# A change to a kernel

A Trainium2 kernel in Tile. Each change is traced through the code before it is run; then its result is given, and at the end why.

## The inputs

From the reference program:

~~~python
kernel_name = 'mk_sandwich_d1_jaxref_r2_48c96b'
~~~

The reference program's inputs, by name, type and shape:

~~~text
L0_attn_r: float32 [8, 2048, 512]
L0_attn_B_re: float32 [64]
L0_attn_B_im: float32 [64]
L0_attn_C_re: float32 [512, 64]
L0_attn_C_im: float32 [512, 64]
L0_attn_P_re: float32 [64]
L0_attn_P_im: float32 [64]
L0_attn_Q_re: float32 [64]
L0_attn_Q_im: float32 [64]
L0_attn_diag_re: float32 [64]
L0_attn_diag_im: float32 [64]
L0_attn_step: float32 [1]
L0_attn_D: float32 [1]
L0_ffn_wf: float32 [512, 512]
L0_ffn_uf: float32 [512, 512]
L0_ffn_bf: float32 [512]
L0_ffn_wi: float32 [512, 512]
L0_ffn_ui: float32 [512, 512]
L0_ffn_bi: float32 [512]
L0_ffn_wc: float32 [512, 512]
L0_ffn_uc: float32 [512, 512]
L0_ffn_bc: float32 [512]
L0_ffn_wo: float32 [512, 512]
L0_ffn_uo: float32 [512, 512]
L0_ffn_bo: float32 [512]
L0_ffn_in_c: float32 [512]
~~~

## The kernel

This version passes the check below. Parts that the changes do not touch are left out, as marked.

~~~python
import math
from contextlib import ExitStack
import numpy as np
import concourse.bass as bass
import concourse.tile as tile
from concourse import mybir
from concourse._compat import with_exitstack
F16 = mybir.dt.float16
F32 = mybir.dt.float32
I32 = mybir.dt.int32
AF = mybir.ActivationFunctionType
ALU = mybir.AluOpType
AX = mybir.AxisListType
PSUM = bass.MemoryType.PSUM
DRAM = bass.MemoryType.DRAM
P = 128
L = 2048
H = 512
NB = 8
NS = 64
NJ = L // P
G = 32
NG = H // G
GB = G * NB
HS = 16
# ... lines 26 to 30 left out
KT = H // P
JF = 4
QC = 4
BP = 2 * P
NQB = NJ // QC
FA11, FA12, FN22, FS1, FS2, FS3, FS4 = range(7)
FB11, FB22, FB21, FT1, FT3, FT2, FT4 = range(7)
UX, UY, UV, UZ = range(4)
FIRST = (((FA11, FB11, UX), (FS2, FT2, UY)), ((FS1, FT1, UV), (FS3, FT3, UZ)))
THEN = ((FA12, FB21, UX), (FN22, FT4, UZ), (FS4, FB22, UV))
# ... lines 41 to 44 left out
def s4_gated_block(ctx, tc, a, dbg=None):
    nc = tc.nc
    V, S, T, Q = nc.vector, nc.scalar, nc.tensor, nc.gpsimd
    dma = nc.sync.dma_start
    const = ctx.enter_context(tc.tile_pool(name="const", bufs=1))
    dram = ctx.enter_context(tc.tile_pool(name="dram", bufs=1, space=DRAM))
    kpad = dram.tile([2, H // HS, 2 * P, HS], F16, name="kpad")
    y_d = dram.tile([NJ, P, H // HS, NB, HS], F32, name="y_d")
    x1_d = dram.tile([NJ, P, NB, H], F32, name="x1_d")
    z_d = dram.tile([NJ, P, NB, H], F32, name="z_d")
    u_d = dram.tile([NJ, P, H], F32, name="u_d")
    wf_d = dram.tile([7, P, 2, 7, 2, BP], F16, name="wf_d")
    uo_d = dram.tile([KT, P, 2, H], F16, name="uo_d")
    cst = const.tile([P, 2 * P + 3 * NJ + 2], F32, name="cst")
    dma(out=cst, in_=a["consts"])
# ... lines 60 to 69 left out
    dma(out=pcol, in_=a["pcol"])
    def col(i):
        return pcol[:, i : i + 1]
    at16 = kp.tile([P, 2, P], F16, name="at16")
    bm16 = kp.tile([P, 2, P], F16, name="bm16")
    aps = kp.tile([P, LEV + 1, 2, P], F16, name="aps")
    ch16 = kp.tile([P, 2, H], F16, name="ch16")
    unsc = const.tile([P, 1], F32, name="unsc")
    def split(hi, lo, src):
        S.activation(hi, src, AF.Copy)
        V.tensor_tensor(lo, src, hi, ALU.subtract)
    nhalf = const.tile([P, NB], F32, name="nhalf")
    V.memset(nhalf, -0.5)
    mu1 = kp.tile([P, NJ, NB], F32, name="mu1")
    rs1 = kp.tile([P, NJ, NB], F32, name="rs1")
    cb = kctx.enter_context(tc.tile_pool(name="cb", bufs=2))
    ectx, mctx, rctx, pctx = ExitStack(), ExitStack(), ExitStack(), ExitStack()
    ce = ectx.enter_context(tc.tile_pool(name="ce", bufs=1))
    cm = mctx.enter_context(tc.tile_pool(name="cm", bufs=1))
    cr = rctx.enter_context(tc.tile_pool(name="cr", bufs=2))
    xp = pctx.enter_context(tc.tile_pool(name="xs", bufs=2, side="right"))
    pm_ = kctx.enter_context(tc.tile_pool(name="pm", bufs=2, space=PSUM))
    with ExitStack() as sctx:
        sp = sctx.enter_context(tc.tile_pool(name="setup", bufs=1, side="right"))
        ps = sctx.enter_context(tc.tile_pool(name="setup_ps", bufs=2, space=PSUM))
        lamb = sp.tile([P, 2 * NS], F32, name="lamb")
        dma(out=lamb, in_=a["lamb"])
        prow = sp.tile([2, 3, 2, NS], F32, name="prow")
        dma(out=prow, in_=a["prow"])
        sg2 = sp.tile([2, 2], F32, name="sg2")
        dma(out=sg2, in_=a["sg2"])
# ... lines 101 to 103 left out
        craw, cs, kk = ck[:, 0], ck[:, 1], ck[:, 2]
        khz = cb.tile([P, 3, H], F16, name="khz", tag="t0", bufs=3)
        kh, zz = khz[:, 0:2], khz[0 : H // HS, 2]
        nc.scalar.dma_start(out=craw, in_=a["ct"])
        V.memset(zz, 0.0)
        for hl in range(2):
            nc.scalar.dma_start(out=kpad[hl, :, 0:P].rearrange("g (i t) h -> g i (t h)", i=4), in_=zz[:, None, :].to_broadcast([H // HS, 4, H]))
# ... lines 111 to 127 left out
        S.activation(dsq, dim, AF.Square)
        S.activation(dsr, dre, AF.Square)
# ... lines 130 to 143 left out
        for q in range(0, NQ, 4):
            ptr = ps.tile([P, 4, P], F32, name="ptr")
            for i in range(4):
                T.transpose(ptr[:, i, :], dcat[:, q + i].rearrange("p c n -> p (c n)"), ident)
            (S.copy if q % 8 else V.tensor_copy)(dT[:, q : q + 4, :], ptr)
        pk = ps.tile([P, NQ, 4], F32, name="pk", tag="ptr")
# ... lines 150 to 160 left out
        def cmul(out, x, y, n, tag):
            w = x.shape[-1]
            t1 = sp.tile([n, 2, w], F32, name="t1" + tag, tag=f"t1_{n}_{w}")
            t2 = sp.tile([n, 2, w], F32, name="t2" + tag, tag=f"t2_{n}_{w}")
            V.tensor_tensor(t1, x, y, ALU.mult)
            V.tensor_tensor(out[:, 0, :], t1[:, 0, :], t1[:, 1, :], ALU.subtract)
# ... lines 167 to 191 left out
        psum_s = ps.tile([8, 2 * NS], F32, name="psum_s", tag="ptr")
# ... lines 193 to 196 left out
        psw = ps.tile([P, P], F32, name="pt")
        for c in range(2):
            T.matmul(psw[:, 0:4], lhsT=s8[:, c].rearrange("p d n -> p (d n)"), rhs=ident[0:8, 4 * c : 4 * c + 4], start=(c == 0), stop=(c == 1))
        cf = sp.tile([P, 4], F32, name="cf")
        V.tensor_scalar(cf[:, 0:1], col(B1), 1.0 / L, None, ALU.mult)
        V.tensor_scalar(cf[:, 1:2], col(B2), sg, 1.0 / L, ALU.mult, ALU.mult)
        V.tensor_scalar(cf[:, 2:3], col(P1), -1.0 / L, None, ALU.mult)
        V.tensor_scalar(cf[:, 3:4], col(P2), nsg, 1.0 / L, ALU.mult, ALU.mult)
        wprod = sp.tile([P, 4], F32, name="wprod")
        V.tensor_tensor(wprod, psw[:, 0:4], cf, ALU.mult)
# ... lines 207 to 239 left out
        V.scalar_tensor_tensor(av[:, 0, :], dgp[:, 0, :], s1i[:, 0, :], tav[:, 0, :], ALU.mult, ALU.subtract)
# ... lines 241 to 258 left out
        pe = ps.tile([P, P], F32, name="pe")
        T.matmul(pe, lhsT=av.rearrange("p c n -> p (c n)"), rhs=bv.rearrange("p c n -> p (c n)"), start=True, stop=True)
        pt = ps.tile([P, P], F32, name="pt")
        T.matmul(pt, lhsT=bv.rearrange("p c n -> p (c n)"), rhs=av.rearrange("p c n -> p (c n)"), start=True, stop=True)
        V.scalar_tensor_tensor(e, ident, dge[:, 0, :], pe, ALU.mult, ALU.add)
        V.scalar_tensor_tensor(e, jmat, dge[:, 1, :], e, ALU.mult, ALU.add)
        V.scalar_tensor_tensor(etr, ident, dge[:, 0, :], pt, ALU.mult, ALU.add)
        V.scalar_tensor_tensor(etr, jmat, ndge, etr, ALU.mult, ALU.add)
        V.tensor_tensor(atr, etr, ident, ALU.add)
        def keep_a(lv, e):
            af = et("af")
            Q.tensor_tensor(af, e, ident, ALU.add)
            split(aps[:, lv, 0, :], aps[:, lv, 1, :], af)
        def double_v(lv, atr):
            n = 1 << lv
            pv = ps.tile([P, P], F32, name="pe")
# ... lines 275 to 277 left out
        for lv in range(1, LEV + 1):
            pe = ps.tile([P, P], F32, name="pe")
            T.matmul(pe, lhsT=atr, rhs=e, start=True, stop=True)
            pt = ps.tile([P, P], F32, name="pt")
            T.matmul(pt, lhsT=e, rhs=atr, start=True, stop=True)
            e2, etr2, atr2 = et("e"), et("etr"), sq16[:, lv]
            V.tensor_tensor(e2, pe, e, ALU.add)
            V.tensor_tensor(etr2, pt, etr, ALU.add)
# ... lines 286 to 288 left out
            atrs.append(atr)
            keep_a(lv, e)
        split(at16[:, 0, :], at16[:, 1, :], atr)
# ... lines 292 to 299 left out
        pm = ps.tile([P, P], F32, name="pt")
# ... lines 301 to 305 left out
        pm2 = ps.tile([P, P], F32, name="pe")
# ... lines 307 to 316 left out
        pb = ps.tile([P, P], F32, name="pt")
        T.transpose(pb, vs, ident)
        split(bm16[:, 0, :], bm16[:, 1, :], pb)
        V.tensor_scalar(cs, craw, nsg, SC, ALU.mult, ALU.mult)
        split(ch16[:, 0, :], ch16[:, 1, :], cs)
        pkk = ps.tile([P, H], F32, name="ptr")
        T.matmul(pkk, lhsT=vs, rhs=cs, start=True, stop=True)
# ... lines 324 to 327 left out
        split(kh[:, 0, :], kh[:, 1, :], kk)
        for hl in range(2):
            dma(out=kpad[hl, :, P : 2 * P].rearrange("g t h -> t g h"), in_=kh[:, hl, :].rearrange("p (g h) -> p g h", h=HS))
    WORDER = (0, 1, 2, 4, 5, 6, 3)
    wjob = {}
    def weight_pieces(w, i):
        sc = SW if w in (0, 1, 2, 3) else SW / 2
        def halves(dst, src, scale):
            S.activation(dst[0], src, AF.Copy, scale=scale)
            V.scalar_tensor_tensor(dst[1], src, scale, dst[0], ALU.mult, ALU.subtract)
        def load():
            wl = wjob[w, i] = FJ.tile([P, 2, H], F32, name="wl")
            dma(out=wl, in_=a["wt"][w].rearrange("(a k) p m -> p k a m", a=2)[:, i])
        def sums(part):
            wl = wjob[w, i]
            a11, a21, a12 = wl[:, 0, 0:BP], wl[:, 0, BP:], wl[:, 1, 0:BP]
            if part == 0:
                ws = wjob["s", w, i] = FJ.tile([P, 4, BP], F32, name="ws")
                V.tensor_tensor(ws[:, 0], a21, wl[:, 1, BP:], ALU.add)
                V.tensor_tensor(ws[:, 2], a11, a21, ALU.subtract)
            else:
                ws = wjob["s", w, i]
                V.tensor_tensor(ws[:, 1], ws[:, 0], a11, ALU.subtract)
                V.tensor_tensor(ws[:, 3], a12, ws[:, 1], ALU.subtract)
        def plain():
            wl = wjob.pop((w, i))
            wr = FJ.tile([P, 3, 2, BP], F16, name="wr")
            halves((wr[:, 0:2, 0], wr[:, 0:2, 1]), wl[:, :, 0:BP], sc)
            halves((wr[:, 2, 0], wr[:, 2, 1]), wl[:, 1, BP:], -sc)
            dma(out=wf_d[WORDER.index(w), :, i, 0:3], in_=wr)
        def summed():
            ws = wjob.pop(("s", w, i))
            wq = FJ.tile([P, 4, 2, BP], F16, name="wq")
            halves((wq[:, :, 0], wq[:, :, 1]), ws, sc)
            dma(out=wf_d[WORDER.index(w), :, i, 3:7], in_=wq)
        return load, lambda: sums(0), lambda: sums(1), plain, summed
    def out_pieces(i):
        def load():
            wl = wjob[7, i] = FJ.tile([P, 2, H], F32, name="wl")
            dma(out=wl, in_=a["wt"][7, 2 * i : 2 * i + 2].rearrange("k p m -> p k m"))
        def split_():
            wl = wjob.pop((7, i))
            wq = FJ.tile([P, 2, 2, H], F16, name="wq")
            S.activation(wq[:, :, 0], wl, AF.Copy, scale=SW / 2)
            V.scalar_tensor_tensor(wq[:, :, 1], wl, SW / 2, wq[:, :, 0], ALU.mult, ALU.subtract)
            dma(out=uo_d[2 * i : 2 * i + 2].rearrange("k p a m -> p k a m"), in_=wq)
        return load, lambda: None, lambda: None, lambda: None, split_
    def first_piece(gt, m):
        un = FJ.tile([P, H], F32, name="un")
        dma(out=un, in_=a["un"][gt, m])
        V.scalar_tensor_tensor(un, un, 1.0, c0r, ALU.mult, ALU.mult, accum_out=puc[:, gt, m : m + 1])
# ... lines 379 to 382 left out
    def lnstat(src, tag):
        n = len(src)
        st = FE.tile([P, n, 6], F32, name="st" + tag)
        mv = FE.tile([P, n, 2], F32, name="mv" + tag, bufs=2)
        rs = FE.tile([P, n], F32, name="rs" + tag, bufs=2)
        for i, v in enumerate(src):
            V.bn_stats(st[:, i], v)
        for i in range(n):
            V.bn_aggr(mv[:, i], st[:, i])
        V.tensor_scalar(rs, mv[:, :, 1], EPS, None, ALU.add)
        return n, mv, rs, tag
    def lnscale(s_, neg=True):
        n, mv, rs, tag = s_
        Q.tensor_tensor(rs, rs, nhalf[:, 0:n], ALU.pow)
        mu = mv[:, :, 0]
        if neg:
            mu = FE.tile([P, n], F32, name="nm" + tag, bufs=2)
            Q.tensor_tensor(mu, mv[:, :, 0], rs, ALU.mult)
            Q.tensor_scalar(mu, mu, -1.0, None, ALU.mult)
        return [(mu[:, i : i + 1], rs[:, i : i + 1]) for i in range(n)]
    xfs = {}
    def forms(q, t, i, xa, pt):
# ... lines 405 to 413 stand in the diff
            S.activation(b1[:, h], pt[h][:, 0:2], AF.Copy)
# ... lines 415 to 422 stand in the diff
        ya = early["y"] = [cb.tile([P, 2, H // HS, 2, HS], F32, name="ya", tag="m", bufs=4) for _ in range(2)]
        xa = cb.tile([P, 2, 2, H], F32, name="xra", tag="t0", bufs=3)
        xb = FJ.tile([P, 2, H], F32, name="xr", tag="wl"), FE.tile([P, 2, H], F32, name="xrb", tag="y")
        for cj in range(QC):
            early[cj] = ya[cj % 2][:, cj // 2], xb[cj // 2] if cj % 2 else xa[:, cj // 2]
        for cj in (0, 2, 1, 3):
            dma(out=early[cj][1], in_=a["r"][0:2, cj * P : (cj + 1) * P].rearrange("t p h -> p t h"))
            dma(out=early[cj][0][:, 0:SE], in_=y_d[cj, :, 0:SE, 0:2])
    def early_y(sl, y):
        v = y.rearrange("p (c b) h -> p c b h", b=NB)
        for i in range(2):
            Q.tensor_copy(early["y"][i][:, :, sl], v[:, i:QC:2, 0:2])
    def early_row(t, parts=(0, 1)):
        st = early.setdefault(("st", t), {})
        def stat(cj):
            y = early[cj][0]
            if t:
                st[cj] = lnstat([y[:, :, t]], "y")
            else:
                sa = st.pop((cj, "a"))
                mv = FE.tile([P, 1, 2], F32, name="mvy", bufs=2)
                rs = FE.tile([P, 1], F32, name="rsy", bufs=2)
# ... lines 445 to 449 left out
        def sum_(cj):
            y, xr = early[cj]
            m, rs = st[cj]
            if t:
                S.activation(y[:, :, t], y[:, :, t], AF.Identity, scale=rs, bias=m)
            else:
                V.tensor_scalar(y[:, :, t], y[:, :, t], m, rs, ALU.subtract, ALU.mult)
            xv = xr[:, t].rearrange("p (g h) -> p g h", h=HS)
            x1 = xr[:, t]
            if t and cj % 2 == 0:
                x1 = FJ.tile([P, H], F32, name="x1e", tag="ws" if cj else "wr")
            early["x1", cj] = x1
            Q.tensor_tensor(x1.rearrange("p (g h) -> p g h", h=HS), y[:, :, t], xv, ALU.add)
        def xstat(cj):
            st[cj] = lnscale(lnstat([early[cj][1][:, t]], "x"), False)[0]
        def xnorm(cj):
            if cj == 1:
                normed["o"] = FJ.tile([P, 2, H], F32, name="xa1", tag="wq")
            x = normed[cj] = normed["o"][:, cj // 2] if cj % 2 else FE.tile([P, H], F32, name="xa", bufs=2)
            V.tensor_scalar(x, early[cj][1][:, t], *st[cj], ALU.subtract, ALU.mult)
        order = [(stat, 0), (stat, 2), (sum_, 0), (stat, 1), (sum_, 2), (stat, 3), (sum_, 1)]
# ... lines 471 to 474 left out
        if 0 in parts and not t:
            for cj in (0, 2, 1, 3):
                sa = st[cj, "a"] = FE.tile([P, 2, 6], F32, name="sa", bufs=4)
                V.bn_stats(sa[:, 0], early[cj][0][:, 0:SE, t])
        if 1 in parts:
# ... lines 480 to 484 left out
    with ExitStack() as cctx:
        px = cctx.enter_context(tc.tile_pool(name="px", bufs=3, space=PSUM, reuse_waits="tile"))
        py = cctx.enter_context(tc.tile_pool(name="py", bufs=3, space=PSUM, reuse_waits="tile"))
        us, xs_, ms, t0s, xgs, pxs, pys, ys = ({} for _ in range(8))
        def stats(j):
            HB, nd = NB // 2, ND[j]
            mv = xp.tile([P, NB, 2], F32, name="mv")
            sm = xp.tile([P, 3, NB], F32, name="sm")
            ve = xp.tile([P, NB], F32, name="ve")
            st = xp.tile([P, NB, 6], F32, name="st")
            xh = []
            for i in range(2):
                tag = ("y", "xg", "y", "xg", "u2")[(2 * j + i) % 5]
                xh.append((cr if tag == "xg" else ce if tag == "u2" else cb).tile([P, HB, H], F32, name="xs", tag=tag, bufs=1 if tag == "u2" else 2))
# ... lines 499 to 503 left out
            na = NB - nd
            for b in range(na):
                jk = xp.tile([P, H], F16, name="jk", bufs=1)
                S.activation(jk, row(nd + b), AF.Copy, accum_out=sm[:, 0, b : b + 1])
            S.mul(sm[:, 1, 0:na], sm[:, 0, 0:na], -1.0 / H)
            for b in range(na):
                jk = xp.tile([P, H], F16, name="jk", bufs=1)
                S.activation(jk, row(nd + b), AF.Square, bias=sm[:, 1, b : b + 1], accum_out=sm[:, 2, b : b + 1])
# ... lines 512 to 516 left out
            xc = xp.tile([P, 2 * G, NB], F32, name="xc")
            for i in range(2):
                bs = slice(i * HB, (i + 1) * HB)
                Q.tensor_tensor(xc[:, :, bs].rearrange("p h b -> p b h"), xh[i][:, :, 0 : 2 * G], mu1[:, j, bs, None].to_broadcast([P, HB, 2 * G]), ALU.subtract)
            V.tensor_tensor(xc, xc, rs1[:, j, None, :].to_broadcast([P, 2 * G, NB]), ALU.mult)
            for g in range(2):
                xv = xc[:, g * G : (g + 1) * G]
                S.activation(us[g][:, j, 0], xv, AF.Copy)
                Q.tensor_tensor(us[g][:, j, 1], xv, us[g][:, j, 0], ALU.subtract)
        def load_x(g):
            us[g] = (cb, cr, ce)[g % 3].tile([P, NJ, 2, G, NB], F16, name="u", tag=f"u{g % 3}", bufs=1)
            for jq in range(NJ // JQ):
                xg = cr.tile([P, JQ, G, NB], F32, name="xg")
                dma(out=xg, in_=a["xr"][jq * JQ : (jq + 1) * JQ, :, g].rearrange("j p h b -> p j h b"))
                xgs[g, jq] = xg
        def norm_x(g, jp, part):
# ... lines 533 to 535 left out
            js = slice(j0, j0 + JP)
            u, xg = us[g], xgs[g, j0 // JQ][:, j0 % JQ : j0 % JQ + JP]
            bc = lambda m: m[:, js, None, :].to_broadcast([P, JP, G, NB])
            if part == 0:
                Q.tensor_tensor(xg, xg, bc(mu1), ALU.subtract)
            elif part == 1:
                V.tensor_tensor(xg, xg, bc(rs1), ALU.mult)
            elif part == 2:
                S.activation(u[:, js, 0], xg, AF.Copy)
            else:
                (V if g == 2 else Q).tensor_tensor(u[:, js, 1], xg, u[:, js, 0], ALU.subtract)
        def chain_in(g, j):
            if j == 0:
                xs_[g] = (ce, cb)[g % 2].tile([P, NJ - 1, 2, GB], F16, name="x", bufs=1)
# ... lines 550 to 556 left out
        def chain_lo(g, j):
# ... lines 558 to 560 left out
            split(x[:, j, 0, :], x[:, j, 1, :], pxt)
# ... lines 562 to 564 left out
        def load_taps(g):
            for sl in (2 * g, 2 * g + 1):
                t0 = cb.tile([P, 2, P, HS], F16, name="t0", bufs=3)
                base = kpad[:, sl, 1 : P + 1, :]
                tap = bass.AP(base.tensor, base.offset, [[HS, P], [2 * P * H, 2], [1, P * HS]])
                dma(out=t0.rearrange("p i t h -> p i (t h)"), in_=tap)
                t0s[sl] = t0
                m = cb.tile([P, 2, P, HS], F16, name="m", bufs=4)
                Q.tensor_copy(m[:, :, 0:4, :], mb[:, :, :, sl * HS : (sl + 1) * HS])
                ms[sl] = m
        def tap_step(sl, lv, k):
            m, n = ms[sl], 1 << lv
            kw = min(n, 512 // HS)
            pmt = pm_.tile([P, 512], F32, name="pmt")
            pv = pmt[:, 0 : kw * HS]
            mm3(pv, lambda i: aps[:, lv, i, :], lambda i: m[:, i, k : k + kw, :].rearrange("p k h -> p (k h)"))
            split(m[:, 0, n + k : n + k + kw, :].rearrange("p k h -> p (k h)"),
                  m[:, 1, n + k : n + k + kw, :].rearrange("p k h -> p (k h)"), pv)
        def tap_steps(g):
            steps = [(lv, k) for lv in range(2, LEV) for k in range(0, 1 << lv, min(1 << lv, 512 // HS))]
            return [(sl, lv, k) for lv, k in steps for sl in (2 * g, 2 * g + 1)]
        def conv_mm(g, hg):
            u, x = us[g], xs_[g]
            if hg % 4 == 0:
                pys[g] = py.tile([P, 4, NJ * NB], F32, name="pyt")
            sl, hm = 2 * g + hg // HS, hg % HS
# ... lines 591 to 593 left out
            mm3(o[:, NB:], lambda i: m[:, i, :, hm], lambda i: x[:, :, i, hg * NB : (hg + 1) * NB], start=False)
        def conv_out(g, c4):
            h4 = c4 * 4 % HS
            sl = (g * G + c4 * 4) // HS
            if h4 == 0:
                ys[sl] = cb.tile([P, NJ * NB, HS], F32, name="y")
            y = ys[sl]
            S.activation(y[:, :, h4 : h4 + 4], pys[g].rearrange("p h c -> p c h"), AF.Gelu, scale=unsc)
            if h4 == HS - 4:
                dma(out=y_d[:, :, sl].rearrange("j p b h -> p j (b h)"), in_=y.rearrange("p (j b) h -> p j (b h)", b=NB))
        def weights(w):
            i = WORDER.index(w)
            wts[w] = (FW if i < 2 else FV if i == 2 else FT).tile([P, 2, 7, 2, BP], F16, name=f"w{w}", bufs=1)
            d = dma(out=wts[w], in_=wf_d[i])
        def conv_last(g):
            u, x = us[g], xs_[g]
            yt = {}
            for j0, j1, hn in ((0, JF, HS), (JF, NJ, 4)):
                n = j1 - j0
                for sl in (2 * g, 2 * g + 1):
                    t0, m = t0s[sl], ms[sl]
                    if j0 == 0:
                        yt[sl] = cb.tile([P, NJ * NB, HS], F32, name="y")
                    y = yt[sl][:, j0 * NB : j1 * NB]
                    for h0 in range(0, HS, hn):
                        pyt = py.tile([P, hn, n * NB], F32, name="pyt")
                        for hm in range(h0, h0 + hn):
                            hg = sl % 2 * HS + hm
                            o, c = pyt[:, hm - h0], NB if j0 == 0 else 0
                            mm3(o, lambda i: t0[:, i, :, hm], lambda i: u[:, j0:j1, i, hg, :], stop=False)
                            mm3(o[:, c:], lambda i: m[:, i, :, hm],
                                lambda i: x[:, max(j0 - 1, 0) : j1 - 1, i, hg * NB : (hg + 1) * NB], start=False)
                        S.activation(y[:, :, h0 : h0 + hn], pyt.rearrange("p h c -> p c h"), AF.Gelu, scale=unsc)
                    if j0 == 0:
                        early_y(sl, yt[sl])
                    dma(out=y_d[j0:j1, :, sl].rearrange("j p b h -> p j (b h)"), in_=y.rearrange("p (j b) h -> p j (b h)", b=NB))
                if j0 == 0:
# ... lines 631 to 637 stand in the diff
        mb = cm.tile([P, 2, 4, H], F16, name="mb")
        for k in range(4):
            pmt = pm_.tile([P, 512], F32, name="pmt")
            lv, src = ((0, None), (0, 0), (1, 0), (1, 1))[k]
            mm3(pmt, lambda i: aps[:, lv, i, :], lambda i: ch16[:, i, :] if src is None else mb[:, i, src, :])
            split(mb[:, 0, k, :], mb[:, 1, k, :], pmt)
        for g in range(2):
            us[g] = (cb, cr, ce)[g % 3].tile([P, NJ, 2, G, NB], F16, name="u", tag=f"u{g % 3}", bufs=1)
        for j in range(NJ):
            stats(j)
            for g in range(2):
                if j < NJ - 1:
                    chain_in(g, j)
                    chain_step(g, j)
        for g in range(2):
            load_taps(g)
            for st_ in tap_steps(g):
                tap_step(*st_)
        pctx.close()
        jobs = [weight_pieces(w, i) for w in WORDER for i in range(2)] + [out_pieces(i) for i in range(2)]
        firsts = [(gt, m) for gt in range(3) for m in range(KT)]
        JS = (2, 5, 8, 12)
        work = {}
        def at(g, s_, f):
            work.setdefault((g, s_), []).append(f)
# ... lines 663 to 676 left out
        for g in range(NG):
            nxt, nn = g + 1 < NG, g < NG - 2
            ahead = g > 0 and nxt
            if g == 1:
                FJ = ctx.enter_context(tc.tile_pool(name="fj", bufs=1, side="right", reuse_waits="tile"))
                c0r = FJ.tile([P, H], F32, name="c0r")
                dma(out=c0r, in_=a["c0r"])
                puc = FJ.tile([P, 3, KT], F32, name="puc")
            if g == NG - 2:
                rctx.close()
                FW = ctx.enter_context(tc.tile_pool(name="fw", bufs=1, side="right", reuse_waits="tile"))
                for w in range(2):
                    weights(w)
            if not nxt:
                ectx.close()
                FV = ctx.enter_context(tc.tile_pool(name="fv", bufs=1, side="right", reuse_waits="tile"))
                FE = ctx.enter_context(tc.tile_pool(name="fe", bufs=1, side="right", reuse_waits="tile"))
                fcol = FE.tile([P, 4, KT], F32, name="fcol")
            with tc.manual_schedule(engines=MAN if nxt else MAN | {mybir.EngineType.SP}):
# ... lines 696 to 703 left out
                if not nxt:
# ... lines 705 to 708 left out
                    weights(2)
# ... lines 710 to 719 left out
                            norm_x(g + 2, *norms.pop(0))
                    conv_mm(g, 2 * s_)
                    if ahead and s_ < NJ - 1:
                        chain_hi(g + 1, s_)
                    conv_mm(g, 2 * s_ + 1)
                    if ahead and s_ < NJ - 1:
                        chain_lo(g + 1, s_)
                    if ahead and 1 <= s_ <= 12:
                        tap_step(*taps[s_ - 1])
                    if ahead and s_ < NJ - 2:
                        chain_in(g + 1, s_ + 1)
                    for f in work.get((g, s_), ()):
                        f()
                conv_out(g, NJ // 2 - 1)
    kctx.close()
    FT = ctx.enter_context(tc.tile_pool(name="ft", bufs=1, reuse_waits="tile"))
    pu = ctx.enter_context(tc.tile_pool(name="pu", bufs=3, space=PSUM, reuse_waits="tile"))
    pq_ = ctx.enter_context(tc.tile_pool(name="pq", bufs=1, space=PSUM, reuse_waits="tile"))
    xrs, xas, cds, units, gates, us_, cfs, heads = {}, {}, {}, {}, {}, {}, {}, {}
# ... lines 739 to 761 stand in the diff
        src = xa if q or t > 1 else [early["x1", i + 2 * h] for h in range(2)]
        def load():
            for h in range(2):
                x = FE.tile([P, H], F32, name="xa", bufs=2)
                if src is xa:
                    dma(out=x, in_=x1_d[QC * q + i + 2 * h, :, t])
                xa.append(x)
        def stat():
            s_.append(lnstat(src, "x"))
        def scale():
            s_.extend(lnscale(s_.pop()))
        def norm():
            for x, v, (nm, rs) in zip(xa, src, s_):
# ... lines 775 to 782 stand in the diff
        for j, (f, b, d, k, i) in enumerate(n):
            bank = d // 2
            T.matmul(u[:, d], lhsT=w(f, b, i == 1, k), rhs=x(f, b, i == 2, k), start=opens and bank not in seen,
                     stop=stop and j == len(n) - 1, skip_group_check=True)
            seen.add(bank)
    def views(key):
        q, t, kind, n = key
        xf = xfs[q, t]
        if kind == "z":
            cs = slice(n * P, (n + 1) * P)
            return (lambda f, b, l, k: xf[:, b, int(l), k, cs], lambda f, b, l, k: wts[3][:, k, f, int(l)]), None
        ms = slice(n * P, (n + 1) * P)
        w, uw, cf = wts[kind], wts.get(4 + kind), cfs.get((q, t - 1))
        return ((lambda f, b, l, k: w[:, k, f, int(l), ms], lambda f, b, l, k: xf[:, b, int(l), k]),
                (lambda f, b, l, k: uw[:, k, f, int(l), ms], lambda f, b, l, k: cf[k][:, b, int(l)]))
    def places(key, prods):
        return [(f, b, {UV: UZ, UZ: UV}.get(d, d) if key[2] == "z" else d) for f, b, d in prods]
    def part_a(key):
        q, t, kind, n = key
        z = kind == "z"
        u = units[key] = pu.tile([P, 4, BP], F32, name="u")
# ... lines 804 to 807 left out
        if z:
            if n == 0:
                gates["z"] = FJ.tile([P, 2, BP], F32, name="zc", tag="un")
            c22 = gates["z"][:, n]
        else:
            g = gates[key] = FJ.tile([P, 4, BP], F32, name="gate2", tag="wq") if kind == 2 else FT.tile([P, 4, BP], F32, name=f"gate{kind}")
# ... lines 814 to 816 left out
        u2s.append(key)
        S.activation(u2, u[:, UX], AF.Copy)
# ... lines 819 to 821 left out
        V.tensor_tensor(u[:, 2:4], u[:, 2:4], u2[:, None].to_broadcast([P, 2, BP]), ALU.add)
    def part_b(key):
# ... lines 824 to 826 left out
        mms(u, places(key, THEN), *wx, False, z or not t)
        if z:
            zt, zc = FT.tile([P, 3, BP], F32, name="zt"), gates["z"]
            S.activation(zt[:, 0], u[:, UX], AF.Copy)
            S.activation(zt[:, 1:3], u[:, 2:4], AF.Copy)
            def store():
                o = z_d[QC * q + n, :, t], z_d[QC * q + n + 2, :, t]
                dma(out=o[0], in_=zt[:, 0:2].rearrange("p a b -> p (a b)"))
                dma(out=o[1][:, 0:BP], in_=zt[:, 2])
                dma(out=o[1][:, BP:], in_=zc[:, n])
            return store
        if t:
            mms(u, THEN, *wc, False, True)
        g = gates[key]
        bs = (bias if t else bias0)[:, kind]
        act = lambda o, s_, b: S.activation(o, s_, AF.Tanh, scale=gsc[kind], bias=b)
        act(g[:, 2], g[:, 2], bs[:, n + 2 : n + 3])
        act(g[:, 0:2], u[:, 0:3:2], bs[:, n : n + 1])
        act(g[:, 3], u[:, UZ], bs[:, n + 2 : n + 3])
# ... lines 846 to 852 stand in the diff
            cds[q, n] = FT.tile([P, 4, BP], F32, name=f"cd{n}")
        cd = cds[q, n]
        for h in range(2):
            hs = slice(2 * h, 2 * h + 2)
            if t == 0:
                V.tensor_scalar(f[:, hs], f[:, hs], 1.0, c0d[:, n + 2 * h : n + 2 * h + 1], ALU.add, ALU.mult)
            else:
                V.scalar_tensor_tensor(f[:, hs], f[:, hs], 1.0, cd[:, hs], ALU.add, ALU.mult)
            V.scalar_tensor_tensor(cd[:, hs], f[:, hs], 0.5, ig[:, hs], ALU.mult, ALU.add)
        ts = f
# ... lines 863 to 875 stand in the diff
            if end:
                u4 = FE.tile([P, KT, 2, H], F16, name="uw", tag="xf")
                dma(out=u4, in_=uo_d.rearrange("k p a m -> p k a m"))
                uws.extend(u4[:, k] for k in range(KT))
                return
            for i, (pool, tag) in enumerate(((FJ, "wl"), (FE, "y"))):
                u2 = pool.tile([P, 2, 2, H], F16, name="uw", tag=tag)
                dma(out=u2, in_=uo_d[2 * i : 2 * i + 2].rearrange("k p a m -> p k a m"))
                uws.extend(u2[:, k] for k in range(2))
        def load_b():
            bo = FE.tile([P, H], F32, name="bo", tag="xa", bufs=2) if end else FT.tile([P, H], F32, name="bo", tag="x1r", bufs=2)
            dma(out=bo, in_=a["bo"])
            uws.append(bo)
        def sums(cj):
            cf, i, cs = cfs[q, NB - 1], cj // 2, slice(cj % 2 * P, (cj % 2 + 1) * P)
            if end and cj % 2:
                u = us[cj - 1]
# ... lines 893 to 899 stand in the diff
        def out(cj):
            p_ = us[cj][:, cj % 2]
            if end:
                V.scalar_tensor_tensor(p_, uws[KT], SW, p_, ALU.mult, ALU.add)
                us_[QC * q + cj] = p_
            else:
                u_ = FT.tile([P, H], F32, name="u_", tag="zr", bufs=4)
                S.activation(u_, p_, AF.Copy)
                if cj == 0:
                    S.mul(uws[KT], uws[KT], SW)
                Q.tensor_tensor(u_, u_, uws[KT], ALU.add)
                uo.append(u_)
        def store():
# ... lines 913 to 919 stand in the diff
            if c not in us_:
                us_[c] = FJ.tile([P, H], F32, name="ur", tag="wr")
                dma(out=us_[c], in_=u_d[c])
            s_["z"] = FT.tile([P, H], F32, name="zr", bufs=4)
            dma(out=s_["z"], in_=z_d[c, :, t])
        def sum_():
            Q.tensor_tensor(s_["z"], s_["z"], us_[c], ALU.add)
        def gate():
            S.activation(s_["z"], s_["z"], AF.Tanh, scale=1.0 / SW)
        def stat():
            s_["s"] = lnstat([s_["z"]], "h")
        def scale():
            s_["s"] = lnscale(s_["s"])[0]
        def load_x():
            s_["x"] = FT.tile([P, H], F32, name="x1r", bufs=2)
            dma(out=s_["x"], in_=x1_d[c, :, t])
        def out():
            nm, rs = s_["s"]
            S.activation(s_["z"], s_["z"], AF.Identity, scale=rs, bias=nm)
            Q.tensor_tensor(s_["x"], s_["x"], s_["z"], ALU.add)
        def store():
            dma(out=a["out"][c, :, t], in_=s_["x"])
        return load, sum_, gate, stat, scale, load_x, out, store
    def tail(q, cj, tp, n):
        c, s_ = QC * q + cj, {}
        def load():
            w = (3, 1, 5, 2, 6, 0)[n // 3]
            if n % 3 == 0:
                tails[w] = (FW if w < 2 else FV if w == 2 else FT).tile([P, 3, 2, H], F32, name="zz", tag=f"w{w}", bufs=1)
            s_["z"] = tails[w][:, n % 3]
            dma(out=s_["z"], in_=z_d[c, :, 2 * tp : 2 * tp + 2])
        def load_x():
# ... lines 952 to 954 left out
            elif i < 3:
                if i == 0:
                    tails[4] = FT.tile([P, 3, 2, H], F32, name="xw", tag="w4", bufs=1)
                s_["x"] = tails[4][:, i]
            else:
                s_["x"] = (FJ, FJ, FE, FT, FJ, FT)[i - 3].tile([P, 2, H], F32, name="xx", tag=("wl", "ws", "y", "gate1", "wq", "gate0")[i - 3])
            dma(out=s_["x"], in_=x1_d[c, :, 2 * tp : 2 * tp + 2])
        def sum_():
            for i in range(2):
                z = s_["z"][:, i]
                V.tensor_tensor(z, z, us_[c], ALU.add)
                S.activation(z, z, AF.Tanh, scale=1.0 / SW)
        def stat():
            s_["s"] = lnscale(lnstat([s_["z"][:, i] for i in range(2)], "h"))
        def norm():
            for i, (nm, rs) in enumerate(s_["s"]):
                S.activation(s_["z"][:, i], s_["z"][:, i], AF.Identity, scale=rs, bias=nm)
# ... lines 972 to 975 left out
        def store():
            dma(out=a["out"][c, :, 2 * tp : 2 * tp + 2], in_=s_["x"])
        return load, load_x, sum_, stat, norm, out, store
    tails = {}
    gsc = (0.5 / SW, 0.5 / SW, 1.0 / SW)
    bias = FE.tile([P, 3, KT], F32, name="bias")
    bias0 = FE.tile([P, 3, KT], F32, name="bias0")
    c0d = FE.tile([P, KT], F32, name="c0d")
    V.tensor_scalar(bias[:, 0:2], fcol[:, 0:2], 0.5, None, ALU.mult)
    V.tensor_copy(bias[:, 2], fcol[:, 2])
    V.tensor_scalar(c0d, fcol[:, 3], 2.0, None, ALU.mult)
    for gt in range(3):
        V.scalar_tensor_tensor(bias0[:, gt], puc[:, gt], 1.0 if gt == 2 else 0.5, bias[:, gt], ALU.mult, ALU.add)
    u2p, u2s = FJ.tile([P, 2, BP], F32, name="u2p", tag="c0r"), []
    todo = {}
    def put(fs, base, ps):
        for f, p in zip(fs, ps):
            todo.setdefault(base + p, []).append(f)
    def go(p):
        for f in todo.pop(p, ()):
            f()
    steps = [(q, t) for q in range(NQB) for t in range(NB)]
# ... lines 998 to 1028 stand in the diff
                put(head(q - 1, r // NB, r % NB), b, [1 + 3 * i + d for d in (0, 2, 4, 6, 8, 9, 10, 12)])
    with tc.manual_schedule(engines=MAN | {mybir.EngineType.SP}):
        before = None
        for n, (q, t) in enumerate(steps):
            zs = [(q, t, "z", i) for i in range(2)]
            gs = [(q, t, gt, mp) for mp in range(2) for gt in (1, 2, 0)]
            def finish(key, p):
                st_ = part_b(key)
                if st_:
                    put([st_], p, [1])
            for sl, key in enumerate(zs + gs if n else gs[:5] + zs + gs[5:]):
                p = 16 * n + 2 * sl
                part_a(key)
                go(p)
                late = n and t and sl == 2
                if sl == 3 and n and t:
                    finish(zs[1], p + 1)
                    before = gs[0]
                if before and not late:
                    finish(before, p + 1)
                if not late:
                    before = key
                go(p + 1)
# ... lines 1052 to 1060 stand in the diff
_CONSTS = {}
def _constants():
    if not _CONSTS:
        th = np.pi * (np.arange(L).reshape(P, NJ)) / L
        c = np.cos(th)
        c.reshape(-1)[L // 2] = 0.0
        s = np.sin(th)
        eye = np.eye(P)
        jm = np.zeros((P, P))
        jm[:NS, NS:] = -np.eye(NS)
        jm[NS:, :NS] = np.eye(NS)
        sgn = np.concatenate([-np.ones(NS), np.ones(NS)])[:, None]
        _CONSTS["consts"] = np.concatenate([eye, jm, c, s, -c, sgn, -sgn], axis=1).astype(np.float32)
        _CONSTS["sg2"] = np.array([[1.0, 0.0], [-1.0, 0.0]], np.float32)
    return _CONSTS
def _arrays(d):
    g = lambda n: np.asarray(d[n], dtype=np.float32)
    a = dict(_constants())
    dup = lambda v: np.concatenate([v, v])
    pair = lambda u, v: np.concatenate([u, v])
# ... lines 1081 to 1091 left out
    r = g("L0_attn_r").reshape(NB, NJ, P, NG, G)
    a["xr"] = r[:, :, ::-1].transpose(1, 2, 3, 4, 0)
    a["rr"] = g("L0_attn_r").reshape(NB, NJ, P, H)[:, :, ::-1].transpose(1, 2, 0, 3)
    w = np.stack([g("L0_ffn_" + n) for n in ("wf", "wi", "wc", "wo", "uf", "ui", "uc", "uo")])
    a["wt"] = w.transpose(0, 2, 1).reshape(8, KT, P, H)
    a["fcol"] = np.stack([g("L0_ffn_" + n).reshape(KT, P) for n in ("bf", "bi", "bc", "in_c")]).transpose(2, 0, 1)
    a["un"] = np.stack([g("L0_ffn_" + n) for n in ("uf", "ui", "uc")]).reshape(3, KT, P, H)
# ... lines 1099 to 1102 left out
def kernel(**inputs):
# ... lines 1104 to 1108 left out
    a["out"] = nc.dram_tensor("out", (NJ, P, NB, H), F32, kind="ExternalOutput").ap()
# ... lines 1110 to 1112 left out
    return np.ascontiguousarray(r.results[0]["out"].transpose(2, 0, 1, 3)).reshape(NB, L, H)
~~~

## The check

Each version is built for the chip and then run in the instruction-level simulator with its race detector on. The run must end, and the outputs must be finite and agree with the reference within bounds. A version can fail by a data race, a semaphore race, a deadlock, NaN or inf, wrong values, a read of memory that it has not written, or a refusal by the build. The simulator fills memory that was never written with NaN and refuses most reads of bytes that still belong to an earlier tile. Tile gives a tile its slot at its first write; tiles of one tag take their slots in the order in which the code first writes them, while other ready work may be reordered; a deadlock over slots is found when the kernel is built. The race detector takes semaphore waits and drains, with what follows from them, as order. Queue order serves between TensorE's matmuls and transposes, except in the row-tile case below; on another engine it does not order a compute instruction's write after an earlier compute instruction's read, whatever the distance. It also counts as data races, when nothing orders them, two engines on one PSUM bank and 32-partition quadrant, reads included; two matmuls from different row tiles of one tiling mode into one bank and quadrant; and two Pool instructions in which different Q7 cores both read or both write the same 16 partitions, the cores being counted from each operand's start partition. A wait on an engine's compute instruction covers its earlier compute instructions. Most reads of SBUF or PSUM bytes last written under another tensor's name are refused, padding included.

## Change 1, to the kernel above

~~~diff
--- before.py
+++ after.py
@@ -405,9 +405,6 @@
         for h in range(2):
             for k in range(KT):
                 T.transpose(pt[h][:, k], xa[h][:, k * P : (k + 1) * P], ident)
-        if i == 0:
-            xfs[q, t] = (FT if t % 2 else FE).tile([P, 7, 2, 2, BP], F16, name="xf")
-        xf, cs = xfs[q, t], slice(i * P, (i + 1) * P)
         b1 = FJ.tile([P, 2, 2, P], F32, name="b1", tag="un")
         ts = FJ.tile([P, 4, 2, P], F32, name="ts", tag="ws")
         for h in range(2):
@@ -415,8 +412,13 @@
         V.tensor_tensor(ts[:, 0:2], pt[1].rearrange("p (a k) c -> p a k c", a=2), b1, ALU.subtract)
         V.tensor_tensor(ts[:, 2], pt[1][:, 2:4], ts[:, 0], ALU.subtract)
         V.tensor_tensor(ts[:, 3], ts[:, 2], pt[0][:, 2:4], ALU.subtract)
-        for f, src in ((slice(0, 3, 2), pt[0].rearrange("p (a k) c -> p a k c", a=2)), (1, pt[1][:, 2:4]), (slice(3, 7), ts)):
-            split(xf[:, f, 0, :, cs], xf[:, f, 1, :, cs], src)
+        def halves():
+            if i == 0:
+                xfs[q, t] = (FT if t % 2 else FE).tile([P, 7, 2, 2, BP], F16, name="xf")
+            xf, cs = xfs[q, t], slice(i * P, (i + 1) * P)
+            for f, src in ((slice(0, 3, 2), pt[0].rearrange("p (a k) c -> p a k c", a=2)), (1, pt[1][:, 2:4]), (slice(3, 7), ts)):
+                split(xf[:, f, 0, :, cs], xf[:, f, 1, :, cs], src)
+        return halves
     early, normed = {}, {}
     SE = H // HS - 4
     def early_tiles():
@@ -631,7 +633,7 @@
                     early_row(0, (1,))
             for i in range(2):
                 pt = [pm_.tile([P, KT, P], F32, name="pmt") for _ in range(2)]
-                forms(0, 0, i, [normed[i], normed[i + 2]], pt)
+                forms(0, 0, i, [normed[i], normed[i + 2]], pt)()
             early_row(1)
             for cj in range(QC):
                 dma(out=x1_d[cj, :, 0], in_=early[cj][1][:, 0])
@@ -739,23 +741,39 @@
     def prep(q, tp, cj, first):
         c, s_ = QC * q + cj, {}
         def load():
-            s_["y"] = (FT if first else FE).tile([P, H // HS, 2, HS], F32, name="y", tag="cd1" if first else "y")
-            dma(out=s_["y"], in_=y_d[c, :, :, 2 * tp : 2 * tp + 2])
+            if first == 2:
+                s_["y"] = [FT.tile([P, H // HS, HS], F32, name="y1", tag="zr", bufs=4) for _ in range(2)]
+                for t in range(2):
+                    dma(out=s_["y"][t], in_=y_d[c, :, :, 2 * tp + t])
+                return
+            y = (FT if first else FE).tile([P, H // HS, 2, HS], F32, name="y", tag="cd1" if first else "y")
+            dma(out=y, in_=y_d[c, :, :, 2 * tp : 2 * tp + 2])
+            s_["y"] = [y[:, :, t] for t in range(2)]
         def load_x():
-            s_["x"] = (FT if first else FJ).tile([P, 2, H], F32, name="xr", tag="cf1" if first else "wl")
-            dma(out=s_["x"], in_=a["r"][2 * tp : 2 * tp + 2, c * P : (c + 1) * P].rearrange("t p h -> p t h"))
+            if first == 2:
+                s_["x"] = [FT.tile([P, H], F32, name="xr1", tag="zr", bufs=4) for _ in range(2)]
+                for t in range(2):
+                    dma(out=s_["x"][t], in_=a["r"][2 * tp + t, c * P : (c + 1) * P])
+                return
+            x = s_["xx"] = (FT if first else FJ).tile([P, 2, H], F32, name="xr", tag="cf1" if first else "wl")
+            dma(out=x, in_=a["r"][2 * tp : 2 * tp + 2, c * P : (c + 1) * P].rearrange("t p h -> p t h"))
+            s_["x"] = [x[:, t] for t in range(2)]
         def stat():
-            s_["s"] = lnstat([s_["y"][:, :, t] for t in range(2)], "y")
+            s_["s"] = lnstat(s_["y"], "y")
         def scale():
             s_["s"] = lnscale(s_["s"])
         def sum_():
             y, xr = s_["y"], s_["x"]
             for t, (nm, rs) in enumerate(s_["s"]):
-                yv, xv = y[:, :, t], xr[:, t].rearrange("p (g h) -> p g h", h=HS)
+                yv, xv = y[t], xr[t].rearrange("p (g h) -> p g h", h=HS)
                 S.activation(yv, yv, AF.Identity, scale=rs, bias=nm)
                 Q.tensor_tensor(xv, yv, xv, ALU.add)
         def store():
-            dma(out=x1_d[c, :, 2 * tp : 2 * tp + 2], in_=s_["x"])
+            if first == 2:
+                for t in range(2):
+                    dma(out=x1_d[c, :, 2 * tp + t], in_=s_["x"][t])
+            else:
+                dma(out=x1_d[c, :, 2 * tp : 2 * tp + 2], in_=s_["xx"])
         return load, load_x, stat, scale, sum_, store
     def turn(q, t, i):
         xa, s_ = [], []
@@ -775,8 +793,8 @@
                 S.activation(x, v, AF.Identity, scale=rs, bias=nm)
         def split_():
             pt = pq_.tile([P, 2, KT, P], F32, name="pt")
-            forms(q, t, i, xa, [pt[:, h] for h in range(2)])
-        return load, stat, scale, norm, split_
+            xa[:] = [forms(q, t, i, xa, [pt[:, h] for h in range(2)])]
+        return load, stat, scale, norm, split_, lambda: xa[0]()
     def mms(u, prods, w, x, opens, stop):
         seen = set()
         n = [(f, b, d, k, i) for f, b, d in prods for k in range(2) for i in range(3)]
@@ -846,7 +864,7 @@
         if kind == 2:
             V.scalar_tensor_tensor(g, gates.pop((q, t, 1, n)), 1.0, g, ALU.add, ALU.mult)
         elif kind == 0:
-            state(q, t, n)
+            return state(q, t, n)
     def state(q, t, n):
         f, ig = gates.pop((q, t, 0, n)), gates.pop((q, t, 2, n))
         if t == 0:
@@ -863,13 +881,17 @@
         V.tensor_tensor(ts[:, 0:2], cd[:, 1:3], cd[:, 0:2], ALU.subtract)
         V.tensor_tensor(ts[:, 2], cd[:, 2], ts[:, 0], ALU.subtract)
         V.tensor_tensor(ts[:, 3], ts[:, 2], cd[:, 3], ALU.subtract)
-        cf = FT.tile([P, 7, 2, BP], F16, name=f"cf{n}", bufs=2 - n)
-        cfs.setdefault((q, t), []).append(cf)
-        parts = ((0, cd[:, 0]), (slice(3, 5), ts[:, 0:2]), (slice(5, 7), ts[:, 2:4]), (slice(1, 3), cd[:, 2:4]))
-        for fs, src in parts:
-            S.activation(cf[:, fs, 0], src, AF.Copy)
-        for fs, src in parts:
-            V.tensor_tensor(cf[:, fs, 1], src, cf[:, fs, 0], ALU.subtract)
+        def halves():
+            cf = FT.tile([P, 7, 2, BP], F16, name=f"cf{n}", bufs=2 - n)
+            cfs.setdefault((q, t), []).append(cf)
+            parts = ((0, cd[:, 0]), (slice(3, 5), ts[:, 0:2]), (slice(5, 7), ts[:, 2:4]), (slice(1, 3), cd[:, 2:4]))
+            for fs, src in parts:
+                S.activation(cf[:, fs, 0], src, AF.Copy)
+            for fs, src in parts:
+                V.tensor_tensor(cf[:, fs, 1], src, cf[:, fs, 0], ALU.subtract)
+        if n:
+            return halves()
+        return halves
     def last(q):
         end, uws, uo, us = q == NQB - 1, [], [], {}
         def load():
@@ -893,7 +915,7 @@
             else:
                 u = pu.tile([P, 4, BP], F32, name="u").rearrange("p (a b) c -> p a (b c)", a=2)
             us[cj] = u
-            ps = [(k, b) for k in range(KT) for b in (((FB11,) if i == 0 else (FB11, FT1)) if k < 2 else ((FB21,) if i == 0 else (FB22,)))]
+            ps = [(k, b) for k in ((0, 2, 1, 3) if end else range(KT)) for b in (((FB11,) if i == 0 else (FB11, FT1)) if k < 2 else ((FB21,) if i == 0 else (FB22,)))]
             for n, (k, b) in enumerate(ps):
                 mm3(u[:, cj % 2], lambda l: cf[k % 2][:, b, l, cs], lambda l: uws[k][:, l],
                     start=(n == 0), stop=(n == len(ps) - 1))
@@ -913,7 +935,8 @@
             for cj in range(QC):
                 dma(out=u_d[QC * q + cj], in_=uo[cj])
         one = lambda f, cj: lambda: f(cj)
-        return [load, load_b] + [one(f, cj) for cj in range(QC) for f in (sums, out)] + ([] if end else [store])
+        each = [one(f, cj) for cj in range(QC) for f in (sums, out)]
+        return [load, load_b] + (each[::2] + each[1::2] if end else each + [store])
     def head(q, cj, t):
         c, s_ = QC * q + cj, {}
         def load():
@@ -998,31 +1021,32 @@
     pairs = [(q, tp) for q in range(NQB) for tp in range(NB // 2)]
     chunks = [(g, cj) for g in range(1, len(pairs)) for cj in (0, 2, 1, 3)]
     at_ = lambda *p: [tuple(range(i, i + 6)) for i in p]
-    when = [(0, p) for p in at_(2, 7, 9)] + [(1, p) for p in at_(1, 6)]
+    when = [(0, (0, 0, 3, 4, 5, 6)), (0, (0, 0, 5, 6, 7, 8)), (0, (9, 9, 11, 12, 13, 14))] + [(1, p) for p in at_(1, 6)]
+    PA, PB = (5, 5, 7, 8, 10, 11), (12, 12, 16, 17, 19, 20)
     for n, (q, t) in enumerate(steps):
         if n > 1 and t:
-            when += [(n, p) for p in at_(1, 6, *((11,) if t in (2, 3) or n == 4 else ()))]
+            when += [(n, p) for p in (at_(5, 10, 15) if t in (2, 3) or n == 4 else at_(5, 10) if t == NB - 1 else (PA, PB))]
     end = last(NQB - 1)
     rows = [tail(NQB - 1, cj, tp, 4 * cj + tp) for cj in range(QC) for tp in range(NB // 2)]
     def early_store():
         for cj in range(QC):
             dma(out=x1_d[cj, :, 1], in_=early["x1", cj])
-    put([lambda: weights(3), early_store] + [lambda w=w: weights(w) for w in (5, 6, 4)], 0, (0, 1, 4, 7, 10))
+    put([early_store] + [lambda w=w: weights(w) for w in (3, 5, 6, 4)], 0, (1, 1, 4, 10, 12))
     for n, (q, t) in enumerate(steps):
         b = 16 * n
         if n + 1 < len(steps):
-            ps = ((2, 5, 6, 7, 8), (9, 10, 11, 12, 13)) if n else ((0, 1, 2, 3, 5), (5, 6, 7, 8, 9))
+            ps = ((2, 5, 6, 7, 8, 9), (9, 10, 11, 12, 13, 14)) if n else ((0, 1, 2, 3, 5, 6), (5, 6, 7, 8, 10, 11))
             for i in range(2):
                 put(turn(*steps[n + 1], i), b, ps[i])
         if q and t == 0:
-            put(last(q - 1), b, (-2, 4, 3, 5, 5, 7, 7, 9, 13, 14, 15))
+            put(last(q - 1), b, (-1, 4, 3, 5, 5, 7, 7, 9, 13, 14, 15))
         if n == len(steps) - 1:
             put(end[:2], b, (2, 3))
             for i in range(3):
                 put(rows[i][:2], b, (8 + 2 * i, 9 + 2 * i))
         for (gp, cj), (n_, p) in zip(chunks, when):
             if n_ == n:
-                put(prep(*pairs[gp], cj, n == 0 and cj != 1), b, p)
+                put(prep(*pairs[gp], cj, (1, 0, 2)[cj] if n == 0 else 0), b, p)
         if q and t:
             for i in range(5 if t < 5 else 4):
                 r = 5 * t - 5 + i - max(t - 5, 0)
@@ -1052,9 +1076,11 @@
         part_b(before)
         for p in sorted(todo):
             go(p)
-        for f in end[2:]:
+        for f in end[2:6]:
             f()
         for n in range(len(rows) + 5):
+            if n % 4 == 0 and n < len(rows):
+                end[6 + n // 4]()
             for st_, d in ((0, -3), (1, -3), (6, 5), (2, 1), (3, 2), (4, 3), (5, 3)):
                 if 0 <= n - d < len(rows) and (st_ > 1 or n - d > 2):
                     rows[n - d][st_]()
~~~

### Trace

1. Hunks in order.
- `forms`: the `xf` tile() call (tag `xf`) and the final splits move into a returned `halves`. They read `pt` (PSUM) and `ts` (FJ `ws`). `b1` (FJ `un`) stays.
- `conv_last`: calls `forms(...)()` at once.
- `prep`: `first == 2` uses four FT `zr` tiles (`y1`, `xr1`). `y` and `x` become lists, and `store` branches.
- `turn`: a sixth stage runs the `halves`.
- `part_b`/`state`: the `cf0` splits are returned as a closure and `cf1` runs at once.
- `last`: k order at the end, and outs after sums.
- Schedule: new positions for preps, weights, turns and `last`.
- Tail: `end[2:6]` first, then an out every fourth n.

2. `forms` in `conv_last`: the closure is called immediately, so `xfs[0, 0]` exists before the manual loop. Order inside is unchanged.

3. `prep`, step 0. The first three chunks are cj 0, 2, 1, and `(1, 0, 2)[cj]` gives 1, 2, 0. For cj 2, `y1` is [P,32,16] F32 and `xr1` is [P,512] F32, both 2 KiB, so two and two fill the four `zr` slots at position 0. They are last read by the store at 8. The other `zr` users, `u_` and the head loads, start at n = 8. `s_["xx"]` is set on the only path whose `store` reads it. These slots are free in time.

4. x1_d rows before use. Turn (0,2), i = 0 loads cj 0 and 2 at 18, and the stores are at 6 and 8. For i = 1 the load at 25 reads cj 1 (stored at 14) and cj 3 (16 + 6 = 22). Each write precedes its read in code.

5. Do prep slots `y` and `wl` collide? PA loads at 5, sums at 10, stores at 11; PB loads at 12, stores at 20; the next step's load is at 21. With `at_(5, 10, 15)`, loads at 10 and 15 follow sums at 9 and 14, and `load_x` at 11 and 16 follows stores at 10 and 15. At t = 7 the last store is at 15. `last` loads at -1, which is also 15, but was put one iteration later, so it stands after that store. At step 0, cj 1 loads at 9 after turn i = 1's `norm` at 8 has read `early["x1", 1]` and `["x1", 3]`, and after `early_store` at 1. No collision.

6. Does the delayed `cf0` append after `cf1`, or lose `ts`? In a steady step gs[2] is finished at sl 5 with p + 1 = 11, so its halves land at 12, after `part_a(gs[4])`. gs[5], which takes `gate0` again, is at sl 7. `cf1` is made at the next step's sl 0, so list order holds. At a q change `cf0` of (q+1,0) takes the slot of (q,6), while `sums(3)` at 13 reads (q,7); two buffers suffice. At step 0 the halves run at 8 and gs[5] is at sl 7. This closes.

7. Weights: `weights(3)` at 1 precedes the z keys at sl 5 of step 0; `weights(4)` at 12 precedes step 1, the first to use it.

8. Turn stages. For n ≥ 1, `split_` is at 8 and 13, the halves at 9 and 14. The next key needing `xf` is at 16, and the slot's previous tile ended at position 1. `pt` and `ts` of i = 0 are consumed at 9, before 13.

9. Tag `un` has one FJ slot, shared by `b1` and by `gates["z"] = FJ.tile([P, 2, BP], F32, name="zc", tag="un")`. In a steady step zc comes from `part_a(zs[0])` at sl 0 and is filled by sl 1. Its last read is the zs[1] store, put at 16n + 8. `split_` i = 0 is at 8 too and stands ahead of that store in the list. Is that a cycle? The ACT write of `b1` waits for a DMA on SP, whose inputs were all issued before `b1`. The DMA goes without ACT's later work, so this ends well. These positions are also unchanged by the diff.

10. Now step 0. Its key order is `gs[:5] + zs + gs[5:]`, so zs[0] is sl 5, p = 10, and zs[1] is sl 6, p = 12. Old turn i = 1 had `split_` at 9, before zc. The new tuple `(5, 6, 7, 8, 10, 11)` puts `split_` at 10. The loop runs `part_a(key)` and then `go(p)`, so `part_a(zs[0])` takes zc first, then `go(10)` runs `forms` and asks for `b1` in the same slot.

11. What must happen before zc is released? `c22 = gates["z"][:, n]` for n = 1 is filled by `part_a(zs[1])` at p = 12. `part_b(zs[1])` at 15 writes `zt` with `S.activation`. The store at 16 then reads `zc[:, n]`, behind the `zt` DMAs on SP. All of it comes after `b1` in code. `S.activation(b1[:, h], ...)` waits for zc's slot. Behind it on ACT stand `S.activation(u2, u[:, UX], AF.Copy)` of zs[1] and the `zt` copies. On VectorE, the first `ts` subtraction reads `b1` and stands before `V.tensor_tensor(u[:, 2:4], ...)` of zs[1]. So b1 → zc release → zs[1] store → ACT and VectorE work behind b1 → b1.

12. Could the scheduler move zs[1] ahead? The loop is under `tc.manual_schedule(engines=MAN | {SP})`, which appears to keep the listed engines in code order. MAN's definition is left out; the cycle needs only ACT or VectorE in it. Could zc be first written after `b1`? The lines writing `c22` are left out, but `c22` is bound in `part_a`, and `part_b` only reads `zc` in its store, so the first write of zc[:, 0] belongs to `part_a(zs[0])`, ahead of `b1`. The tile order is zc, then `b1`.

13. Tail: `out(n // 4)` runs at n = 0, 4, 8, 12, and row 4cj's `sum_` comes at 4cj + 1, so `us_[c]` is set first. The k order (0, 2, 1, 3) keeps `start` and `stop` on the first and last matmul.

14. Forecast: the build should find a slot deadlock in step 0, where `b1` of turn (0,1), i = 1 waits for the `un` slot held by zc, whose release needs instructions queued behind `b1`. It does not depend on timing. What remains uncertain is the unseen MAN and the unseen line writing `c22`.

Verdict before the run: it deadlocks (chance of passing: 9 in 100).

### Result

The version deadlocked.

~~~text
DeadlockException: Deadlock detected!
Tile b1_9799 (needed by I-9801, InstActivation from kernel.py::411) is waiting for a slot of tag 'un' of pool 'fj' (bufs=1); all of that tag's slots are held by zc_9782.
Tile u_9903 (needed by I-9904, InstMatmult from kernel.py::803) is waiting for a slot of tag 'u' (without tag= or offset=, a tile's tag is its name) of pool 'pu' (bufs=3); all of that tag's slots are held by u_9688, u_9757, u_9842.
If the tiles on a line above must be live at the same time, raise bufs= for their tag or give some of them another tag.
  line 1136, in kernel: with tile.TileContext(nc, **TCKW) as tc:
~~~

## Trying a fix

Steps 10 and 11 found it: `zc_9782` holds the only `un` slot when `b1_9799` asks for it at position 10 of step 0. The second line follows: `u_9903` needs a `pu` slot whose holders wait for ACT work behind I-9801. Here the transposes and `b1` go back ahead of `part_a(zs[0])`, while the halves may stay at 11.

~~~diff
--- before.py
+++ after.py
@@ -1036,5 +1036,5 @@
         b = 16 * n
         if n + 1 < len(steps):
-            ps = ((2, 5, 6, 7, 8, 9), (9, 10, 11, 12, 13, 14)) if n else ((0, 1, 2, 3, 5, 6), (5, 6, 7, 8, 10, 11))
+            ps = ((2, 5, 6, 7, 8, 9), (9, 10, 11, 12, 13, 14)) if n else ((0, 1, 2, 3, 5, 6), (5, 6, 7, 8, 9, 11))
             for i in range(2):
                 put(turn(*steps[n + 1], i), b, ps[i])
~~~

At 9, `b1` is written and read in code before `part_a(zs[0])` makes `zc` at 10, so the tag order reverses and the cycle is gone. The single `pt` buffer is free by then, since the first half's splits run at 6, and `norm` at 8 precedes the transposes. `ts` and `pt` live until 11 with no other printed user between. The remaining risk is a fault in the moved preps or deferred `cf0` splits that the build had not reached. Chance of passing: 85 in 100.

The patched version passed the check.

The run confirms that `b1` at 9 clears the deadlock and that the later lines build and pass; the patched version was not run on a chip. It cures the fault and gives up only the delay of `split_` to 10, with the halves still at 11. The order of `b1` before `part_a(zs[0])` matters only while both tiles share one slot: another tag for `b1` is a second place to mend, untested.

## Why change 1 failed

The rule that decides the case comes from the message and the check: a tag with one slot serves its tiles in the order of their first writes in code, and each holds the slot until its last access. A tile requested while the slot is held may not stand, in a queue kept in code order, ahead of work that the holder's last reader needs.

Before the change, `split_` of the second half stood at 9 in step 0, so `b1` was written and read before the first z key made `zc` at 10.

On a chip. The build stops while the instructions are being ordered, so no program exists and nothing reaches a chip.

The trace in hindsight. The forecast was right. Steps 10 and 11 decided it and hold. The message shows `zc_9782` holding the slot when `b1_9799` asks, which settles step 12's doubt over the unseen `c22` write. It does not print `MAN`; that ACT or VectorE is kept in code order is inferred from the deadlock. Step 9 leaves out a third tile of the tag, `un` of `first_piece`; the message names `zc` as the holder, so the verdict does not turn on it. Step 9's steady order, with `split_` at 8 ahead of the store in the list, is not contradicted, as the patched version keeps those positions and passes. The trace did not foresee the second line, on tag `u`.

To carry over. When a schedule position moves by one, list every tile sharing a single-slot tag with the moved code and check, per iteration, which is first written first and whether the holder's last reader needs work that is queued behind the new request, counting the irregular first step separately. A last reader that merely comes later in code is no fault, as the store in step 9's steady step shows.
